# A change to a kernel

A Trainium2 kernel in raw Bass. Each change is traced through the code before it is run; then its result is given, and at the end why.

## The inputs

The reference program's inputs, by name, type and shape:

~~~text
x: float32 [2, 64, 64, 128]
L0_conv_w_qkv: float32 [128, 384]
L0_conv_pos_emb_h: float32 [127, 32]
L0_conv_pos_emb_w: float32 [127, 32]
L1_conv_w_in: float32 [128, 512]
L1_conv_conv_w: float32 [3, 3, 1, 256]
L1_conv_conv_b: float32 [256]
L1_conv_w_xproj: float32 [256, 40]
L1_conv_w_dt: float32 [8, 256]
L1_conv_b_dt: float32 [256]
L1_conv_A_log: float32 [256, 16]
L1_conv_D_param: float32 [256]
L1_conv_ln_w: float32 [256]
L1_conv_ln_b: float32 [256]
L1_conv_w_out: float32 [256, 128]
L2_attn_w_query: float32 [128, 128]
L2_attn_w_key: float32 [128, 128]
L2_attn_w_value: float32 [128, 128]
L2_ffn_sigma: float32 [16]
L2_ffn_phi: float32 [4096, 16]
L2_ffn_M_u: float32 [4, 3, 128, 128]
L2_ffn_M_phi_plus: float32 [4, 16, 128, 128]
L2_ffn_M_phi_minus: float32 [4, 16, 128, 128]
L2_ffn_log_weights: float32 [4]
L2_ffn_gumbel: float32 [4]
L3_attn_Wk: float32 [8, 64, 128]
L3_attn_Wq: float32 [8, 64, 128]
L3_attn_Wv: float32 [8, 128, 128]
L3_ffn_router_w: float32 [128, 8]
L3_ffn_router_b: float32 [8]
L3_ffn_expert_w: float32 [8, 128, 128]
L3_ffn_expert_b: float32 [8, 128]
~~~

## The kernel

This version passes the check below. Parts that the changes do not touch are left out, as marked.

~~~python
from contextlib import ExitStack
import concourse.bass as bass
from concourse import mybir
F32 = mybir.dt.float32
F32R = mybir.dt.float32r
ALU = mybir.AluOpType
ACT = mybir.ActivationFunctionType
AX = mybir.AxisListType
P = 128
BATCH = 2
SIDE = 64
L = SIDE * SIDE
TOK = BATCH * L
TW = 512
NT = TOK // TW
NTB = L // TW
KT = L // P
class Mem:
# ... lines 19 to 32 left out
    def sb(self, name, shape, dtype=F32):
        return self.stack.enter_context(self.nc.sbuf_tensor(f"{self.stage}_{name}", shape, dtype))
    def ps(self, name, shape, dtype=F32):
        return self.stack.enter_context(self.nc.psum_tensor(f"{self.stage}_ps_{name}", shape, dtype))
    def sem(self, name):
        self.held.append(self.stack.enter_context(self.nc.semaphore(f"{self.stage}_sem_{name}")))
        return self.held[-1]
# ... lines 40 to 43 left out
        self.eng, self.sem, self.n = eng, sem, 0
    def step(self, ins):
        self.n += 1
        ins.then_inc(self.sem, 1)
    def done(self):
        self.eng.wait_ge(self.sem, self.n)
    def link(self, ins):
        self.step(ins)
        self.done()
def group_norm(nc, stage, x, xn, group_mean, eps, addend=None, x_sum=None):
    with Mem(nc, stage) as m:
        xs = m.sb("x", [P, TOK])
# ... lines 56 to 88 left out
        def _(dve):
            own_chain = Chain(dve, own)
            dve.wait_ge(loaded, 16 * BATCH * (1 if more is None else 2))
            if more is not None:
                for b in range(BATCH):
                    part = slice(b * L, (b + 1) * L)
# ... lines 95 to 113 left out
            for b in range(BATCH):
                part = slice(b * L, (b + 1) * L)
# ... lines 116 to 125 left out
def layer_norm(nc, stage, x, xn, channel_mean, ident_in, eps):
    LOT = 4
    LOTS, COLS = NT // LOT, LOT * TW // P
    with Mem(nc, stage) as m:
        xs, xc, sq = m.sb("x", [P, TOK]), m.sb("centred", [P, TOK]), m.sb("square", [P, TOK])
        cm, ident = m.sb("channel_mean", [P, P]), m.sb("ident", [P, P])
# ... lines 132 to 138 left out
        def at(t):
            return slice(t * TW, (t + 1) * TW)
        @block.sync
        def _(sp):
            sp.dma_start(cm[:, :], channel_mean).then_inc(weights, 16)
            sp.dma_start(ident[:, :], ident_in).then_inc(weights, 16)
            for q in range(LOTS):
                part = slice(q * LOT * TW, (q + 1) * LOT * TW)
                sp.dma_start(xs[:, part], x[:, part]).then_inc(loaded[q], 16)
            for q in range(LOTS):
                part = slice(q * LOT * TW, (q + 1) * LOT * TW)
# ... lines 150 to 197 left out
        def _(dve):
# ... lines 199 to 202 left out
            def invert(q):
                dve.wait_ge(deviation, q + 1)
                dve.reciprocal(rstd[:, q, :], std[:, q, :]).then_inc(recip, 1)
            for t in range(NT):
# ... lines 207 to 209 left out
                dve.tensor_tensor(xc[:, at(t)], xs[:, at(t)], mean_ps[:, t % 2, :], ALU.subtract).then_inc(centred, 1)
                if t % LOT == 1 and t > LOT:
                    invert(t // LOT - 1)
# ... lines 213 to 215 left out
            invert(LOTS - 1)
# ... lines 217 to 219 left out
def bias_attention(nc, stage, xn, att, w_heads, emb_h, emb_w, cells_in, ident_in, sums, inverses):
    HEADS, D = 4, 32
    SCALE = 1.0 / float(D) ** 0.5
    QT, KC = TW // P, L // TW
    UNITS = QT * KC
    ITS = BATCH * HEADS
    GROUPS, NEAR = 4, 16
    SLOTS, LAG = 8, 3
# ... lines 228 to 244 stand in the diff
        xs = m.sb("xn", [P, L])
        w = m.sb("w", [P, 2 * P + D])
        raw_eh, raw_ew = m.sb("raw_emb_h", [P, 2 * SIDE - 1]), m.sb("raw_emb_w", [P, 2 * SIDE - 1])
# ... lines 248 to 253 stand in the diff
        r1 = m.sb("row_bias_shifted", [SIDE, TW])
        rh, rl = m.sb("row_bias_high", [SIDE, TW], F32R), m.sb("row_bias_low", [SIDE, TW], F32R)
        vv = m.sb("v_parts", [P, KT, P], F32R)
        mx64, mx = m.sb("max_by_row", [P, QT, SIDE]), m.sb("max", [P, QT])
        pt = m.sb("probs", [P, SLOTS, TW])
        ph, pl = m.sb("probs_high", [P, SLOTS, TW], F32R), m.sb("probs_low", [P, SLOTS, TW], F32R)
        dn, num, o32 = m.sb("weighed", [3 * D, TW]), m.sb("numerator", [D, TW]), m.sb("out", [D, TW])
# ... lines 261 to 267 stand in the diff
        ql_in = [m.sem("ql_in0"), m.sem("ql_in1")]
        scored, expd, weighed = m.sem("scored"), m.sem("expd"), m.sem("weighed")
        low_pool, low_dve = m.sem("low_pool"), m.sem("low_dve")
        emptied, summed, inverted, divided = m.sem("emptied"), m.sem("summed"), m.sem("inverted"), m.sem("divided")
        sum_out, sum_in, inverse_out, inverse_in, stored = (
            m.sem(n) for n in ("sum_out", "sum_in", "inverse_out", "inverse_in", "stored"))
        block = m.block()
        def f(ap):
            return ap.bitcast(F32)
        def scored_at(row, i): return row * KT + (i + 1 + 2 * KT)
        def expd_at(row, i): return row * KT + (i + 5)
        def weighed_at(row, i): return row * KT + (i + 1 + SLOTS)
        def wait_low(eng, row, i):
            if i % SLOTS == DVE_SLOT:
                eng.wait_ge(low_dve, row * ON_DVE + (i // SLOTS + 2))
            else:
                eng.wait_ge(low_pool, row * ON_POOL + (pool_tiles_before(i) + SLOTS))
        def wait_probs_free(eng, row, i):
            if i % SLOTS == DVE_SLOT:
                eng.wait_ge(low_dve, row * ON_DVE + (i // SLOTS + 1))
            else:
                eng.wait_ge(low_pool, row * ON_POOL + (pool_tiles_before(i) + 1))
        @block.sync
        def _(sp):
            for dst, src in ((raw_eh, emb_h), (raw_ew, emb_w), (ident, ident_in), (xs, cells_in)):
                sp.dma_start(dst[:], src).then_inc(const, 16)
            sp.wait_ge(tables_ok, 1)
            sp.dma_start(xs[:, :], xn[:, 0:L]).then_inc(image_in, 16)
            sp.dma_start(w[:, :], w_heads[0:P, :]).then_inc(w_in, 16)
            def copy_q(it):
# ... lines 298 to 307 stand in the diff
                    sp.dma_start(f(ql[rows, slot, :, :]), src.to_broadcast((rows.stop - rows.start, GROUPS, TW))).then_inc(ql_in[slot], 16)
            def copy_rows(it, j):
                row, slot = it * NTB + j, j % 2
                sp.wait_ge(shifted, row + 2)
                for g in range(GROUPS):
                    for first, part in ((D, rh), (D + NEAR, rl)):
                        sp.dma_start(f(ql[first:first + NEAR, slot, g, :]), f(part[g * NEAR:(g + 1) * NEAR, :])).then_inc(ql_in[slot], 16)
            def send_sums(row):
                sp.wait_ge(summed, row + 1)
                sp.dma_start(sums, dn[2 * D:2 * D + 1, :]).then_inc(sum_out, 16)
                sp.wait_ge(sum_out, row * 16 + 16)
                sp.dma_start(col[:, :], sums.rearrange("a (p c) -> (a p) c", c=QT)).then_inc(sum_in, 16)
            def spread_inverses(row):
                sp.wait_ge(inverted, row + 1)
# ... lines 322 to 330 stand in the diff
                row0 = it * NTB
                copy_common(it, 0)
                copy_rows(it, 0)
# ... lines 334 to 356 stand in the diff
            pe.sem_inc(scored, 2 * KT)
            pe.sem_inc(weighed, SLOTS)
# ... lines 359 to 416 stand in the diff
                if i == 0:
# ... lines 418 to 448 stand in the diff
                        weigh(it, j - 1, KT + i - LAG)
# ... lines 450 to 511 stand in the diff
            with pool.Fori(0, ITS * NTB) as row:
                for i in range(KT):
                    if i % SLOTS == DVE_SLOT:
                        continue
                    slot = i % SLOTS
                    pool.wait_ge(expd, expd_at(row, i))
                    pool.wait_ge(weighed, weighed_at(row, i - SLOTS))
                    pool.tensor_tensor(pl[:, slot, :], pt[:, slot, :], f(ph[:, slot, :]), ALU.subtract).then_inc(low_pool, 1)
        @block.vector
        def _(dve):
            dve.sem_inc(low_dve, 1)
            dve.sem_inc(emptied, 2)
            dve.sem_inc(divided, 1)
            dve.sem_inc(max_taken, 2)
            dve.sem_inc(shifted, 1)
            for s in ql_in:
                dve.sem_inc(s, 1)
            dve.memset(f(vv[:, :, 2 * D:P]), 1.0)
            dve.wait_ge(const, 64)
            for raw, parts in ((raw_eh, eh), (raw_ew, ew)):
# ... lines 532 to 534 left out
            for raw, parts in ((raw_eh, eh), (raw_ew, ew)):
# ... lines 536 to 539 left out
            dve.tensor_copy(k2[D:2 * D, :], xs[D:2 * D, :])
            dve.tensor_copy(k2[SIDE:P, :], xs[SIDE:P, :])
            dve.tensor_copy(km[SIDE:P, :], xs[SIDE:P, :]).then_inc(tables_ok, 1)
            chain = Chain(dve, own)
            def divide_first(row):
                o = ps[:, OUT0 + row % 2, :]
                dve.wait_ge(weighed, weighed_at(row, KT - 1))
                if row:
                    dve.wait_ge(sum_out, 16 * row)
                dve.wait_ge(emptied, row + 2)
                dve.tensor_copy(dn[:, :], o[0:3 * D, :]).then_inc(summed, 1)
                dve.wait_ge(summed, row + 1)
                dve.wait_ge(divided, row + 1)
                dve.tensor_tensor(num[:, :], dn[0:D, :], o[D:2 * D, :], ALU.add).then_inc(emptied, 1)
            def invert(row):
                dve.wait_ge(sum_in, 16 * (row + 1))
                if row:
                    dve.wait_ge(inverse_out, 16 * row)
                dve.reciprocal(rc[:, :], col[:, :]).then_inc(inverted, 1)
            def divide_last(row):
                dve.wait_ge(inverse_in, 16 * (row + 1))
                dve.wait_ge(emptied, row + 3)
                if row:
                    dve.wait_ge(stored, 16 * row)
# ... lines 564 to 581 stand in the diff
                dve.tensor_tensor(rl[:, :], r1[:, :], f(rh[:, :]), ALU.subtract).then_inc(shifted, 1)
            def take_low(row, i):
                slot = i % SLOTS
                dve.wait_ge(expd, expd_at(row, i))
                dve.wait_ge(weighed, weighed_at(row, i - SLOTS))
# ... lines 587 to 593 stand in the diff
                elif kind == "k":
                    ins = dve.scalar_tensor_tensor(k2[0:D, cols], bank[0:D, :], SCALE, f(km[0:D, cols]), ALU.mult, ALU.subtract)
                elif kind == "w":
                    if t == 0:
                        dve.wait_ge(qm_in, it * 32 + 32)
                    low, high = (q[SIDE:P, :].rearrange("p (x y) -> p y x", y=SIDE)[:, 8 * t:8 * t + 8, :] for q in (qc, qm))
# ... lines 600 to 639 stand in the diff
INNER_TILES, STATES, RANK, DIRS = 2, 16, 8, 4
W = 1024
CHUNKS = L // W
def in_chunks(steps):
    return steps.rearrange("p (q t) -> p q t", t=W)
def scan_order(image, direction):
    part, (step, _), base = list(image.ap[0]), image.ap[1], image.offset
# ... lines 647 to 650 left out
    last = base + (L - 1) * step
    strides = (SIDE, 1) if direction == 2 else (1, SIDE)
    return bass.AP(image.tensor, last, [part] + [[-s * step, SIDE] for s in strides])
def mamba_prepare(nc, stage, xn, gates, u_img, delta, du, bc, w_in, conv_w, conv_b, w_x, w_dt, b_dt, ident_in):
    PADW = SIDE + 2
    ROWS = TW // SIDE
    PE_CONV = NTB // 2
    plan = []
    for b in range(BATCH):
        for ct in range(INNER_TILES):
            plan += [(kind, b, ct, t) for kind in ("inner", "gate") for t in range(NTB)]
            plan += [("conv", b, ct, t) for t in range(PE_CONV)]
# ... lines 663 to 666 left out
    number = {job: n for n, job in enumerate(plan)}
    dve_jobs = [job for job in plan if job[0] in on_dve]
    act_jobs = []
    for job in plan:
        if job[0] not in on_dve:
# ... lines 672 to 677 left out
    with Mem(nc, stage) as m:
        xs, wi = m.sb("xn", [P, L]), m.sb("w_in", [P, 4 * P])
        cw, cb, bd = m.sb("conv_w", [P, INNER_TILES, 9]), m.sb("conv_b", [P, INNER_TILES]), m.sb("b_dt", [P, INNER_TILES])
        wx, wd, ident = m.sb("w_x", [P, INNER_TILES, 64 + RANK]), m.sb("w_dt", [RANK, INNER_TILES * P]), m.sb("ident", [P, P])
# ... lines 682 to 685 left out
        s, e, ln = m.sb("step", [P, L]), m.sb("exp", [P, L]), m.sb("log", [P, L])
        one = m.sb("one", [P, 1])
# ... lines 688 to 690 left out
        ps = m.ps("all", [P, 8, TW])
# ... lines 692 to 740 left out
        def _(pe):
            pe.wait_ge(const, 112)
            pe.wait_ge(diagonals, 18)
            for n, (kind, b, ct, t) in enumerate(plan):
                if n >= 8:
                    before = plan[n - 8]
# ... lines 747 to 750 left out
                cols, bank = slice(t * TW, (t + 1) * TW), ps[:, n % 8, :]
# ... lines 752 to 755 left out
                elif kind == "conv":
                    pe.wait_ge(act_taken, act_number["inner", b, ct, last] + 1)
                    for tap in range(9):
                        src = padded[:, ROWS * t + tap // 3:ROWS * t + tap // 3 + ROWS, tap % 3:tap % 3 + SIDE]
# ... lines 760 to 772 left out
        def _(act):
            act.wait_ge(const, 112)
            act.wait_ge(border, 1)
            for kind, b, ct, t in act_jobs:
                g = b * INNER_TILES + ct
                cols = slice(t * TW, (t + 1) * TW)
                if kind == "conv" and t >= PE_CONV:
                    act.wait_ge(convolved, (g - 1) * PE_CONV + t + 1)
                    bank = cv[:, t % 2, :]
# ... lines 782 to 877 left out
def mamba_scan(nc, stage, delta, du, bc, ys, a_log, pick_in, ident_in):
    UNITS = DIRS * STATES
    GROUPS = BATCH * INNER_TILES
    BACK = UNITS - 3 * STATES
# ... lines 882 to 885 left out
        raw_pick, pick, ident = m.sb("raw_pick", [64, 32]), m.sb("pick", [64, 32], F32R), m.sb("ident", [P, P])
# ... lines 887 to 898 left out
        weighed, summed, y_taken, stored = m.sem("weighed"), m.sem("summed"), m.sem("y_taken"), m.sem("stored")
# ... lines 900 to 902 left out
        def weighed_at(u0, u): return u0 + (u + 1 + BACK)
# ... lines 904 to 1055 left out
        xs = m.sb("x", [P, L])
# ... lines 1057 to 1176 left out
    SCALE = float(P) ** -0.5
    QT, KC = TW // P, L // TW
    UNITS = QT * KC
    BLOCKS = BATCH * NTB
    JOBS = 3 * NTB
    SLOTS = 8
    with Mem(nc, stage) as m:
        xs = m.sb("xn", [P, L])
        w = m.sb("w", [P, 3, P])
        ident, ones = m.sb("ident", [P, P]), m.sb("ones", [P, P])
        raw_first, first = m.sb("raw_first", [P, P]), m.sb("first", [P, P], F32R)
        qh, ql = m.sb("q_high", [P, L], F32R), m.sb("q_low", [P, L], F32R)
# ... lines 1189 to 1191 left out
        mx8, mx = m.sb("max_chunks", [P, QT, KC]), m.sb("max", [P, QT])
        mxw = m.sb("max_wide", [P, QT, P])
        shift = m.sb("shift", [P, 2, TW], F32R)
        pt = m.sb("probs", [P, SLOTS, TW])
        acc = m.sb("probs_sum", [P, 2, TW])
        inv, res, o = m.sb("inverse", [P, TW]), m.sb("x", [P, 2, TW]), m.sb("out", [P, 2, TW])
        ps = m.ps("all", [P, 8, TW])
        MAX0, OUT0, SUM = 3, 5, 7
        const, first_ok, ones_ok, entered = m.sem("const"), m.sem("first_ok"), m.sem("ones_ok"), m.sem("entered")
        image_in, filled, copied, taken, own = m.sem("image_in"), m.sem("filled"), m.sem("copied"), m.sem("taken"), m.sem("own")
        fetched = m.sem("fetched")
        max_filled, max_taken, wide_ok = m.sem("max_filled"), m.sem("max_taken"), m.sem("wide_ok")
        turned, shifted = m.sem("turned"), m.sem("shifted")
        scored, expd, weighed, added = m.sem("scored"), m.sem("expd"), m.sem("weighed"), m.sem("added")
        summed, inverted, scaled, done = m.sem("summed"), m.sem("inverted"), m.sem("scaled"), m.sem("done")
# ... lines 1207 to 1209 left out
        def f(ap):
            return ap.bitcast(F32)
# ... lines 1212 to 1255 left out
                def max_unit(row, u, head=False):
                    if u == 0:
                        pe.wait_ge(fetched, row + 1)
                    if u >= 2 or not head:
                        pe.wait_ge(max_taken, row * UNITS + (u - 1))
                    at = slice(u // KC * P, (u // KC + 1) * P)
                    keys = slice(u % KC * TW, (u % KC + 1) * TW)
                    pe.matmul(ps[:, MAX0 + u % 2, :], qn[:, at], kh[:, keys], start=True, stop=True).then_inc(max_filled, 1)
                def turn(row):
                    pe.wait_ge(wide_ok, row + 1)
                    for k in range(QT):
                        ins = pe.matmul(ps[:, MAX0, k * P:(k + 1) * P], mxw[:, k, :], ident[:, :], start=True, stop=True)
                    ins.then_inc(turned, 1)
                def score(row, queries, slot, i, head=False):
                    if i == 0:
                        pe.wait_ge(shifted, row + 1)
                    if i >= 3:
                        pe.wait_ge(expd, row * KT + (i - 2))
                    elif i < 2 and not head:
                        pe.wait_ge(expd, row * KT + (i - 1))
                    bank, keys = ps[:, i % 3, :], slice(i * P, (i + 1) * P)
                    pe.matmul(bank, first[:, :], shift[:, slot, :], start=True, stop=False)
                    pe.matmul(bank, kh[:, keys], qh[:, queries], start=False, stop=False)
                    pe.matmul(bank, kh[:, keys], ql[:, queries], start=False, stop=False)
                    pe.matmul(bank, kl[:, keys], qh[:, queries], start=False, stop=True).then_inc(scored, 1)
# ... lines 1281 to 1284 left out
                def attend(row, start, slot, head=False, tail=False):
                    queries, following = bass.ds(start, TW), bass.ds(start + TW, TW)
                    unit = 0
                    for i in range(KT):
                        if i == 2 and not head:
                            finish(row - 1, 1 - slot)
                        if not tail:
                            while unit < UNITS and unit < (i - 4) * 1.6:
                                max_unit(row + 1, unit)
                                unit += 1
                            if i == KT - 5:
                                turn(row + 1)
                        if i + 2 < KT:
                            score(row, queries, slot, i + 2)
                        elif not tail and i == KT - 2:
                            score(row + 1, following, 1 - slot, 0)
                        pe.wait_ge(expd, row * KT + (i + 1))
                        if i == 0:
                            pe.wait_ge(scaled, row + 1)
                        pe.matmul(ps[:, OUT0 + slot, :], v[:, i, :], pt[:, i % SLOTS, :], start=(i == 0), stop=(i == KT - 1)).then_inc(weighed, 1)
                    if tail:
                        finish(row, slot)
                    else:
                        score(row + 1, following, 1 - slot, 1)
# ... lines 1309 to 1407 left out
RANGES = 4
def spectral_prepare(nc, stage, xn, x, y0, u_tok, scales, logits_in, gumbel_in, sigma_in, m_u, ident_in, exchange_in, rank_in):
    TAPS, K = 3, 16
    with Mem(nc, stage) as m:
        pad = TAPS - 1
        xs = m.sb("xn", [P, BATCH, L + pad])
        y = m.sb("y", [P, TOK])
        ident, mu, mr = m.sb("ident", [P, P]), m.sb("m_u", [P, 4, TAPS * P]), m.sb("m_range", [P, RANGES, TAPS * P])
        ut, exchange = m.sb("u_tok", [P, TOK]), m.sb("exchange", [P, P])
        flipped, reversed_ok = m.sem("flipped"), m.sem("reversed_ok")
        z, e4, soft, hard, key, rank = (m.sb(n, [P, 4]) for n in ("logits", "exp", "soft", "hard", "key", "rank"))
# ... lines 1419 to 1422 left out
        shifted, expd, rooted = m.sem("shifted"), m.sem("expd"), m.sem("rooted")
        turned, copied, ranged, auto, added, stored, scales_ok = (
            m.sem(n) for n in ("turned", "copied", "ranged", "auto", "added", "stored", "scales_ok"))
# ... lines 1426 to 1518 left out
def spectral(nc, stage, u_tok, y0, y_out, scales_in, phi, m_phi):
    K, HALF = 16, L // 2
    CW = 256
# ... lines 1522 to 1538 left out
        ps = m.ps("all", [P, 6, TW])
# ... lines 1540 to 1545 left out
        def f(ap):
            return ap.bitcast(F32)
# ... lines 1548 to 1691 left out
        xs, res = m.sb("xn", [P, TOK]), m.sb("x", [P, TOK])
        ident, wks, wvs = m.sb("ident", [P, P]), m.sb("wk", [P, H * KQ]), m.sb("wv", [P, H * P])
# ... lines 1694 to 1702 left out
        loaded, turned, copied, grammed = (m.sem(n) for n in ("loaded", "turned", "copied", "grammed"))
# ... lines 1704 to 1780 left out
        xs, res = m.sb("xn", [P, TOK]), m.sb("x", [P, TOK])
        ident, rw, ew = m.sb("ident", [P, P]), m.sb("router_w", [P, E]), m.sb("expert_w", [P, E * P])
# ... lines 1783 to 1786 left out
        rest, hit, key, gate = (m.sb(n, [P, BLK, E]) for n in ("rest", "hit", "key", "gate"))
# ... lines 1788 to 1793 left out
        logits, gated, shifted, expd, mixed, turned, accd, turned_ok = (
            m.sem(n) for n in ("logits", "gated", "shifted", "expd", "mixed", "turned", "accd", "turned_ok"))
# ... lines 1796 to 1887 left out
        return nc.dram_tensor(name, shape, F32, kind="Internal").ap()
# ... lines 1889 to 1934 left out
    first = np.zeros((P, P), np.float32)
    first[0] = 1
# ... lines 1937 to 1945 left out
        "w_heads": np.concatenate(heads, 0), "emb_h": np.tile(i["L0_conv_pos_emb_h"].T, (4, 1)), "emb_w": np.tile(i["L0_conv_pos_emb_w"].T, (4, 1)),
        "w_in": i["L1_conv_w_in"], "conv_w": tiles(i["L1_conv_conv_w"].reshape(9, 2 * P).T), "conv_b": i["L1_conv_conv_b"].reshape(2, P).T,
# ... lines 1948 to 1971 left out
~~~

## The check

Each version is built for the chip and then run in the instruction-level simulator with its race detector on. The run must end, and the outputs must be finite and agree with the reference within bounds. A version can fail by a data race, a semaphore race, a deadlock, NaN or inf, wrong values, a read of memory that it has not written, or a refusal by the build. The simulator fills memory that was never written with NaN and refuses most reads of bytes that still belong to an earlier tile. The race detector takes semaphore waits and drains, with what follows from them, as order. Queue order serves between TensorE's matmuls and transposes, except in the row-tile case below; on another engine it does not order a compute instruction's write after an earlier compute instruction's read, whatever the distance. It also counts as data races, when nothing orders them, two engines on one PSUM bank and 32-partition quadrant, reads included; two matmuls from different row tiles of one tiling mode into one bank and quadrant; and two Pool instructions in which different Q7 cores both read or both write the same 16 partitions, the cores being counted from each operand's start partition. A wait on an engine's compute instruction covers its earlier compute instructions. Most reads of SBUF or PSUM bytes last written under another tensor's name are refused, padding included.

## Change 1, to the kernel above

~~~diff
--- before.py
+++ after.py
@@ -228,17 +228,34 @@
     DVE_SLOT = 5
     ON_DVE = KT // SLOTS
     ON_POOL = KT - ON_DVE
-    RATE = 1.28
-    jobs = [(kind, t) for kind in ("q", "k", "h", "w") for t in range(NTB)] + [("v", 0), ("v", 1)]
-    JOBS = len(jobs)
+    EARLY, READY = 12, 19
+    LAST = slice(L - TW, L)
+    plan = [(0, "q", 0), (0, "q", 1), (1, "q", 2), (2, "q", 3), (2, "q", 4), (3, "q", 5), (4, "q", 6), (4, "q", 7),
+            (5, "k", 7), (6, "k", 0), (7, "k", 1), (7, "w", 0), (8, "w", 1), (9, "w", 2), (9, "w", 3), (10, "w", 4),
+            (11, "w", 5), (11, "w", 6), (12, "w", 7), (13, "k", 2), (13, "h", 0), (14, "k", 3), (15, "h", 1), (15, "h", 2),
+            (16, "h", 3), (17, "h", 4), (17, "h", 5), (18, "k", 4), (19, "h", 6), (19, "h", 7), (22, "k", 5), (26, "k", 6),
+            (27, "v", 0), (KT, "v", 1)]
+    jobs = [(kind, t) for _, kind, t in plan]
+    place = [(3, 4, 7)[n % 3] if n < 11 else (3, 4, 5, 7)[n % 4] if n < 19 else (5, 7)[n % 2] for n in range(len(plan))]
     number = {job: n for n, job in enumerate(jobs)}
-    split_too = [job for job in jobs if job[0] != "h"]
-    SPLITS = len(split_too)
+    for kind, t, bank in (("k", 5, 5), ("k", 6, 5), ("v", 0, 7), ("v", 1, 5)):
+        place[number[kind, t]] = bank
+    before = [max((k for k in range(n) if place[k] == place[n]), default=None) for n in range(len(plan))]
+    JOBS, SPLITS = len(jobs), sum(kind != "h" for kind, _ in jobs)
+    FIRST_KEYS = (7, 0, 1, 2, 3, 4, 5, 6)
+    FIRST_UNITS = {14: 3, 15: 3, 16: 3, 17: 3, 18: 3, 19: 3, 20: 2, 21: 1, 23: 2, 24: 2, 25: 1, 27: 3, 28: 3}
     QL_LOADS = 16 * (2 + 2 * GROUPS)
-    BANKS = (0, 1, 2, 7)
-    MAX0, OUT0, TURNED_BIAS = 3, 5, 7
-    def splits_before(n):
-        return sum(job[0] != "h" for job in jobs[:n])
+    MAX0, OUT0, TURNED = 3, 5, 7
+    def splits(n):
+        return sum(kind != "h" for kind, _ in jobs[:n])
+    def units(row_in_head, i):
+        part = []
+        if row_in_head + 1 < NTB:
+            done, to_do = (EARLY, UNITS - EARLY) if row_in_head else (0, UNITS)
+            part += [(row_in_head + 1, done + u) for u in range(to_do) if u * READY // to_do == i]
+        if row_in_head + 2 < NTB and i >= KT - EARLY:
+            part.append((row_in_head + 2, i - (KT - EARLY)))
+        return part
     def pool_tiles_before(i):
         return sum(k % SLOTS != DVE_SLOT for k in range(i))
     with Mem(nc, stage) as m:
@@ -248,6 +265,7 @@
         eh, ew = m.sb("emb_h", [P, 2 * SIDE], F32R), m.sb("emb_w", [P, 2 * SIDE], F32R)
         ident = m.sb("ident", [P, P])
         km, k2 = m.sb("k_high_and_column", [P, L], F32R), m.sb("k_low_and_cell", [P, L], F32R)
+        q_last, k_last, k2_last = (m.sb(n, [P, TW], F32R) for n in ("q_of_last", "k_high_of_last", "k_low_of_last"))
         qm, qc = m.sb("q_and_column_bias", [P, L], F32R), m.sb("q_parts", [P, L], F32R)
         ql = m.sb("q_and_row_bias", [P, 2, GROUPS, TW], F32R)
         r32 = m.sb("row_bias", [SIDE, L])
@@ -261,7 +279,7 @@
         col, rc, wide = m.sb("sums", [P, QT]), m.sb("inverse", [P, QT]), m.sb("inverse_wide", [D, TW])
         ps = m.ps("all", [P, 8, TW])
         const, parts_ok, tables_ok = m.sem("const"), m.sem("parts_ok"), m.sem("tables_ok")
-        image_in, w_in, qm_in = m.sem("image_in"), m.sem("w_in"), m.sem("qm_in")
+        image_in, w_in, qm_in, last_in = m.sem("image_in"), m.sem("w_in"), m.sem("qm_in"), m.sem("last_in")
         filled, copied, split = m.sem("filled"), m.sem("copied"), m.sem("split")
         max_filled, max_taken, max_ok = m.sem("max_filled"), m.sem("max_taken"), m.sem("max_ok")
         bias_turned, turned, own, shifted = m.sem("bias_turned"), m.sem("turned"), m.sem("own"), m.sem("shifted")
@@ -298,10 +316,16 @@
                 sp.wait_ge(split, it * SPLITS + NTB)
                 sp.dma_start(f(qm[0:D, :]), f(qc[0:D, :])).then_inc(qm_in, 16)
                 sp.dma_start(f(qm[D:2 * D, :]), f(qc[2 * D:3 * D, :])).then_inc(qm_in, 16)
+            def copy_last(it):
+                sp.wait_ge(copied, (it + 1) * JOBS)
+                sp.wait_ge(split, (it + 1) * SPLITS)
+                sp.wait_ge(scored, scored_at(it * NTB, -1))
+                for dst, src in ((q_last, qm), (k_last, km), (k2_last, k2)):
+                    sp.dma_start(f(dst[:, :]), f(src[:, LAST])).then_inc(last_in, 16)
             def copy_common(it, j):
                 row, slot, cols = it * NTB + j, j % 2, slice(j * TW, (j + 1) * TW)
                 if j == 0:
-                    sp.wait_ge(split, it * SPLITS + 3 * NTB)
+                    sp.wait_ge(split, it * SPLITS + splits(number["w", NTB - 1] + 1))
                 sp.wait_ge(scored, scored_at(row, -1 - KT))
                 for rows in (slice(0, D), slice(SIDE, P)):
                     src = f(qc[rows, cols]).rearrange("p (a t) -> p a t", a=1)
@@ -322,9 +346,10 @@
                 sp.dma_start(inverses.rearrange("a (p c) -> (a p) c", c=QT), rc[:, :]).then_inc(inverse_out, 16)
                 sp.wait_ge(inverse_out, row * 16 + 16)
                 sp.dma_start(wide[:, :], inverses.to_broadcast((D, TW))).then_inc(inverse_in, 16)
-            def store(it, j):
+            def store(row):
+                it, j = row // NTB, row % NTB
                 b, h = it // HEADS, it % HEADS
-                sp.wait_ge(divided, it * NTB + j + 2)
+                sp.wait_ge(divided, row + 2)
                 sp.dma_start(att[h * D:(h + 1) * D, b * L + j * TW:b * L + (j + 1) * TW], o32[:, :]).then_inc(stored, 16)
             copy_q(0)
             for it in range(ITS):
@@ -334,23 +359,24 @@
                 for j in range(NTB):
                     if j + 1 < NTB:
                         copy_common(it, j + 1)
-                    if j >= 1:
+                    elif it + 1 < ITS:
+                        copy_q(it + 1)
+                    if row0 + j >= 1:
                         send_sums(row0 + j - 1)
                         spread_inverses(row0 + j - 1)
-                        store(it, j - 1)
-                    elif it + 1 < ITS:
-                        b, h = (it + 1) // HEADS, (it + 1) % HEADS
-                        sp.wait_ge(filled, (it + 1) * JOBS)
-                        if h == 0:
+                        store(row0 + j - 1)
+                    if j == 1:
+                        copy_last(it)
+                        if it + 1 < ITS:
+                            b, h = (it + 1) // HEADS, (it + 1) % HEADS
+                            sp.wait_ge(filled, (it + 1) * JOBS)
                             sp.dma_start(xs[:, :], xn[:, b * L:(b + 1) * L]).then_inc(image_in, 16)
-                        sp.dma_start(w[:, :], w_heads[h * P:(h + 1) * P, :]).then_inc(w_in, 16)
+                            sp.dma_start(w[:, :], w_heads[h * P:(h + 1) * P, :]).then_inc(w_in, 16)
                     if j + 1 < NTB:
                         copy_rows(it, j + 1)
-                send_sums(row0 + NTB - 1)
-                if it + 1 < ITS:
-                    copy_q(it + 1)
-                spread_inverses(row0 + NTB - 1)
-                store(it, NTB - 1)
+            send_sums(ITS * NTB - 1)
+            spread_inverses(ITS * NTB - 1)
+            store(ITS * NTB - 1)
             sp.wait_ge(stored, 16 * ITS * NTB)
         @block.tensor
         def _(pe):
@@ -359,58 +385,65 @@
             pe.wait_ge(const, 64)
             pe.wait_ge(parts_ok, 1)
             pe.wait_ge(tables_ok, 1)
-            def bank_free(it, n):
-                if n < len(BANKS):
-                    if n == 0:
-                        pe.wait_ge(expd, expd_at(it * NTB, -1))
-                    return
-                pe.wait_ge(copied, it * JOBS + (n - 3))
-                if splits_before(n - 3) > splits_before(n - 4):
-                    pe.wait_ge(split, it * SPLITS + splits_before(n - 3))
-            def prepare(it):
-                pe.wait_ge(w_in, it * 16 + 16)
-                for n, (kind, t) in enumerate(jobs):
-                    if kind == "v":
-                        break
-                    bank_free(it, n)
-                    o = ps[:, BANKS[n % 4], :]
-                    if kind in ("q", "k"):
-                        part = 0 if kind == "q" else 1
-                        ins = pe.matmul(o, w[:, part * P:(part + 1) * P], xs[:, t * TW:(t + 1) * TW], start=True, stop=True)
-                    else:
-                        if n == number["h", 0]:
-                            pe.wait_ge(split, it * SPLITS + NTB)
-                        for k in range(8):
-                            x = 8 * t + k
-                            if kind == "h":
-                                table, moving = eh, qc[:, x * SIDE:(x + 1) * SIDE]
-                            else:
-                                table, moving = ew, qc[:, :].rearrange("d (x y) -> d y x", y=SIDE)[:, x, :]
-                            ins = pe.matmul(o[0:SIDE, k * SIDE:(k + 1) * SIDE], table[:, SIDE - 1 - x:2 * SIDE - 1 - x], moving, start=True, stop=True)
-                    ins.then_inc(filled, 1)
-                pe.wait_ge(copied, it * JOBS + number["v", 0])
-                pe.wait_ge(split, it * SPLITS + splits_before(number["v", 0]))
-                pe.wait_ge(qm_in, it * 32 + 32)
-            def project_v(it, t):
+            def made(it, off, n):
+                pe.wait_ge(copied, it * JOBS + (off * JOBS + n))
+                pe.wait_ge(split, it * SPLITS + (off * SPLITS + splits(n)))
+            def job(it, off, n):
+                kind, t = jobs[n]
+                if before[n] is not None:
+                    made(it, off, before[n] + 1)
+                elif off:
+                    pe.wait_ge(shifted, it * NTB + (NTB + 1))
+                    pe.wait_ge(emptied, it * NTB + (NTB + 1))
+                if n == 0:
+                    pe.wait_ge(w_in, it * 16 + (off * 16 + 16))
+                    pe.wait_ge(image_in, it * 16 + (off * 16 + 16))
+                o = ps[:, place[n], :]
+                if kind in ("q", "k"):
+                    part = 0 if kind == "q" else 1
+                    ins = pe.matmul(o, w[:, part * P:(part + 1) * P], xs[:, t * TW:(t + 1) * TW], start=True, stop=True)
+                else:
+                    made(it, off, number["q", NTB - 1] + 1)
+                    for k in range(8):
+                        x = 8 * t + k
+                        if kind == "h":
+                            table, moving = eh, qc[:, x * SIDE:(x + 1) * SIDE]
+                        else:
+                            table, moving = ew, qc[:, :].rearrange("d (x y) -> d y x", y=SIDE)[:, x, :]
+                        ins = pe.matmul(o[0:SIDE, k * SIDE:(k + 1) * SIDE], table[:, SIDE - 1 - x:2 * SIDE - 1 - x], moving, start=True, stop=True)
+                ins.then_inc(filled, 1)
+            def project_v(it, off, t):
                 half, k = t // (KT // 2), t % (KT // 2)
-                ins = pe.matmul(ps[:, half, k * D:(k + 1) * D], xs[:, t * P:(t + 1) * P], w[:, 2 * P:2 * P + D], start=True, stop=True)
+                n = number["v", half]
+                if k == 0:
+                    made(it, off, before[n] + 1)
+                ins = pe.matmul(ps[:, place[n], k * D:(k + 1) * D], xs[:, t * P:(t + 1) * P], w[:, 2 * P:2 * P + D], start=True, stop=True)
                 if k == KT // 2 - 1:
                     ins.then_inc(filled, 1)
             def max_unit(row, j, u):
-                if u == 0:
-                    pe.wait_ge(shifted, row + 1)
                 pe.wait_ge(max_taken, row * UNITS + (u + 1))
                 at, keys = slice(j * TW + u // KC * P, j * TW + (u // KC + 1) * P), slice(u % KC * TW, (u % KC + 1) * TW)
                 pe.matmul(ps[:, MAX0 + u % 2, :], qm[:, at], km[:, keys], start=True, stop=True).then_inc(max_filled, 1)
+            def first_unit(it, off, u):
+                chunk = FIRST_KEYS[u // QT]
+                if u == 0:
+                    made(it, off, number["w", NTB - 1] + 1)
+                    pe.wait_ge(qm_in, it * 32 + (off * 32 + 32))
+                if u % QT == 0:
+                    made(it, off, number["k", chunk] + 1)
+                pe.wait_ge(max_taken, it * (NTB * UNITS) + (off * NTB * UNITS + u + 1))
+                at, keys = slice(u % QT * P, (u % QT + 1) * P), slice(chunk * TW, (chunk + 1) * TW)
+                pe.matmul(ps[:, MAX0 + u % 2, :], qm[:, at], km[:, keys], start=True, stop=True).then_inc(max_filled, 1)
             def turn_bias(row, j):
+                pe.wait_ge(shifted, row + 1)
                 for k in range(QT):
                     at = slice(j * TW + k * P, j * TW + (k + 1) * P)
-                    ins = pe.matmul(ps[:, TURNED_BIAS, k * SIDE:(k + 1) * SIDE], r32[:, at], ident[0:SIDE, 0:SIDE], start=True, stop=True)
+                    ins = pe.matmul(ps[:, TURNED, k * SIDE:(k + 1) * SIDE], r32[:, at], ident[0:SIDE, 0:SIDE], start=True, stop=True)
                 ins.then_inc(bias_turned, 1)
             def turn(row):
                 pe.wait_ge(max_ok, row + 1)
                 for k in range(QT):
-                    ins = pe.matmul(ps[0:SIDE, MAX0, k * P:(k + 1) * P], mx[:, k:k + 1].to_broadcast((P, SIDE)), ident[:, :], start=True, stop=True)
+                    ins = pe.matmul(ps[0:SIDE, TURNED, k * P:(k + 1) * P], mx[:, k:k + 1].to_broadcast((P, SIDE)), ident[:, :], start=True, stop=True)
                 ins.then_inc(turned, 1)
             def score(it, j, i):
                 row, slot = it * NTB + j, j % 2
@@ -418,31 +451,54 @@
                     pe.wait_ge(ql_in[slot], it * (QL_LOADS * NTB // 2) + ((j // 2 + 1) * QL_LOADS + 1))
                 pe.wait_ge(expd, expd_at(row, i - 2 if i < 2 else i - 3))
                 o, keys, queries = ps[:, i % 3, :], slice(i * P, (i + 1) * P), slice(j * TW, (j + 1) * TW)
-                pe.matmul(o, km[:, keys], qm[:, queries], start=True, stop=False)
-                pe.matmul(o, k2[:, keys], ql[:, slot, i // (KT // GROUPS), :], start=False, stop=True).then_inc(scored, 1)
+                one, two, q_side = km[:, keys], k2[:, keys], qm[:, queries]
+                if j == NTB - 1:
+                    if i == 0:
+                        pe.wait_ge(last_in, it * 48 + 48)
+                    q_side = q_last[:, :]
+                    if i >= KT - TW // P:
+                        keys = slice(i * P - LAST.start, (i + 1) * P - LAST.start)
+                        one, two = k_last[:, keys], k2_last[:, keys]
+                pe.matmul(o, one, q_side, start=True, stop=False)
+                pe.matmul(o, two, ql[:, slot, i // (KT // GROUPS), :], start=False, stop=True).then_inc(scored, 1)
             def weigh(it, j, i):
                 row = it * NTB + j
                 wait_low(pe, row, i)
                 if i == 0:
                     pe.wait_ge(emptied, row + 1)
+                if j == 0 and i in (0, KT // 2):
+                    made(it, 0, number["v", 2 * i // KT] + 1)
                 o = ps[:, OUT0 + j % 2, :]
                 pe.matmul(o, vv[:, i, :], ph[:, i % SLOTS, :], start=(i == 0), stop=False)
                 pe.matmul(o, vv[:, i, :], pl[:, i % SLOTS, :], start=False, stop=(i == KT - 1)).then_inc(weighed, 1)
-            def attend(it, j):
-                row, unit = it * NTB + j, 0
+            def attend(it, j, following):
+                row = it * NTB + j
+                first_done = 0
                 for i in range(KT):
+                    for block_of, u in units(j, i):
+                        max_unit(it * NTB + block_of, block_of, u)
                     if j + 1 < NTB:
-                        while unit < UNITS and unit < (i + 1) * RATE:
-                            max_unit(row + 1, j + 1, unit)
-                            unit += 1
                         if i == 4:
                             turn_bias(row + 1, j + 1)
-                        if i == 26:
+                        if i == READY:
                             turn(row + 1)
                     if i + 2 < KT:
                         score(it, j, i + 2)
                     elif j + 1 < NTB:
                         score(it, j + 1, i + 2 - KT)
+                    if following:
+                        for n, (tile, kind, t) in enumerate(plan):
+                            if tile == i and kind != "v":
+                                job(it, 1, n)
+                        if 20 <= i < 28:
+                            for t in range(2):
+                                project_v(it, 1, 2 * (i - 20) + t)
+                        for u in range(FIRST_UNITS.get(i, 0)):
+                            first_unit(it, 1, first_done)
+                            first_done += 1
+                        if i == 28:
+                            made(it, 1, number["v", 0] + 1)
+                            turn_bias(it * NTB + NTB, 0)
                     if i >= LAG:
                         weigh(it, j, i - LAG)
                     elif j:
@@ -450,62 +506,84 @@
                 if j == NTB - 1:
                     for i in range(KT - LAG, KT):
                         weigh(it, j, i)
-            def attend_all(it):
-                row0 = it * NTB
-                turn_bias(row0, 0)
-                for u in range(UNITS):
-                    max_unit(row0, 0, u)
-                    project_v(it, u)
-                turn(row0)
-                pe.wait_ge(copied, it * JOBS + JOBS)
-                pe.wait_ge(split, it * SPLITS + SPLITS)
-                for i in range(2):
-                    score(it, 0, i)
+                    if following:
+                        start(it, 1)
+            def start(it, off):
+                row = it * NTB + off * NTB
+                turn(row)
+                for t in range(KT // 2, KT):
+                    project_v(it, off, t)
+                made(it, off, number["k", 6] + 1)
+                if off:
+                    for i in range(2):
+                        score(it + 1, 0, i)
+                else:
+                    for i in range(2):
+                        score(it, 0, i)
+            for n, (kind, t) in enumerate(jobs):
+                if kind != "v":
+                    job(0, 0, n)
+            for u in range(UNITS):
+                first_unit(0, 0, u)
+                if u < KT // 2:
+                    project_v(0, 0, u)
+            made(0, 0, number["v", 0] + 1)
+            turn_bias(0, 0)
+            start(0, 0)
+            with pe.Fori(0, ITS - 1) as it:
                 for j in range(NTB):
-                    attend(it, j)
-            with pe.Fori(0, BATCH) as b:
-                with pe.Fori(0, HEADS) as h:
-                    it = b * HEADS + h
-                    pe.wait_ge(image_in, b * 16 + 16)
-                    prepare(it)
-                    attend_all(it)
+                    attend(it, j, j == NTB - 1)
+            for j in range(NTB):
+                attend(ITS - 1, j, False)
         @block.scalar
         def _(act):
             act.sem_inc(expd, 4)
-            def prepare(it):
-                for n, (kind, t) in enumerate(jobs):
-                    cols, bank = slice(t * TW, (t + 1) * TW), ps[:, BANKS[n % 4], :]
-                    act.wait_ge(filled, it * JOBS + (n + 1))
-                    if kind == "q":
-                        if t == 0:
-                            for s in ql_in:
-                                act.wait_ge(s, it * (QL_LOADS * NTB // 2) + 1)
-                        ins = act.activation(qc[:, cols], bank, ACT.Copy)
-                    elif kind == "k":
-                        ins = act.activation(km[0:SIDE, cols], bank[0:SIDE, :], ACT.Copy, scale=SCALE)
-                    elif kind == "h":
-                        if t == 0:
-                            act.wait_ge(shifted, it * NTB + 1)
-                        ins = act.activation(r32[:, cols], bank[0:SIDE, :], ACT.Copy)
-                    elif kind == "w":
-                        dst = qm[SIDE:P, :].rearrange("p (x y) -> p y x", y=SIDE)[:, 8 * t:8 * t + 8, :]
-                        ins = act.activation(dst, bank[0:SIDE, :].rearrange("p (y x) -> p y x", x=SIDE), ACT.Copy)
-                    else:
-                        if t == 0:
-                            act.wait_ge(weighed, weighed_at(it * NTB, -1))
-                        t0 = t * KT // 2
-                        ins = act.activation(vv[:, t0:t0 + KT // 2, 0:D], ps[:, t, :].rearrange("p (t d) -> p t d", d=D), ACT.Copy)
-                    ins.then_inc(copied, 1)
-            with act.Fori(0, ITS) as it:
-                prepare(it)
-                with act.Fori(0, NTB) as j:
-                    row = it * NTB + j
-                    for i in range(KT):
-                        act.wait_ge(scored, scored_at(row, i))
-                        wait_probs_free(act, row, i)
-                        act.activation(pt[:, i % SLOTS, :], ps[:, i % 3, :], ACT.Exp)
-                        act.wait_ge(weighed, weighed_at(row, i - SLOTS))
-                        act.activation(ph[:, i % SLOTS, :], ps[:, i % 3, :], ACT.Exp).then_inc(expd, 1)
+            def take(it, off, n):
+                kind, t = jobs[n]
+                cols, bank = slice(t * TW, (t + 1) * TW), ps[:, place[n], :]
+                act.wait_ge(filled, it * JOBS + (off * JOBS + n + 1))
+                if kind == "q":
+                    if off and t == 0:
+                        for s in ql_in:
+                            act.wait_ge(s, it * (QL_LOADS * NTB // 2) + (QL_LOADS * NTB // 2 + 1))
+                    ins = act.activation(qc[:, cols], bank, ACT.Copy)
+                elif kind == "k":
+                    ins = act.activation(km[0:SIDE, cols], bank[0:SIDE, :], ACT.Copy, scale=SCALE)
+                elif kind == "h":
+                    if off and t == 0:
+                        act.wait_ge(shifted, it * NTB + (NTB + 1))
+                    ins = act.activation(r32[:, cols], bank[0:SIDE, :], ACT.Copy)
+                elif kind == "w":
+                    dst = qm[SIDE:P, :].rearrange("p (x y) -> p y x", y=SIDE)[:, 8 * t:8 * t + 8, :]
+                    ins = act.activation(dst, bank[0:SIDE, :].rearrange("p (y x) -> p y x", x=SIDE), ACT.Copy)
+                else:
+                    if off:
+                        act.wait_ge(weighed, weighed_at(it * NTB + (NTB - 1), KT // 2 - 1 if t == 0 else KT - 1))
+                    t0 = t * KT // 2
+                    ins = act.activation(vv[:, t0:t0 + KT // 2, 0:D], bank.rearrange("p (t d) -> p t d", d=D), ACT.Copy)
+                ins.then_inc(copied, 1)
+            def exponentials(row, i):
+                act.wait_ge(scored, scored_at(row, i))
+                wait_probs_free(act, row, i)
+                act.activation(pt[:, i % SLOTS, :], ps[:, i % 3, :], ACT.Exp)
+                act.wait_ge(weighed, weighed_at(row, i - SLOTS))
+                act.activation(ph[:, i % SLOTS, :], ps[:, i % 3, :], ACT.Exp).then_inc(expd, 1)
+            def block_of(row):
+                for i in range(KT):
+                    exponentials(row, i)
+            for n in range(JOBS):
+                take(0, 0, n)
+            with act.Fori(0, ITS - 1) as it:
+                with act.Fori(0, NTB - 1) as j:
+                    block_of(it * NTB + j)
+                for i in range(KT):
+                    exponentials(it * NTB + (NTB - 1), i)
+                    for n, (tile, kind, t) in enumerate(plan):
+                        if tile == i - 1:
+                            take(it, 1, n)
+                take(it, 1, number["v", 1])
+            with act.Fori((ITS - 1) * NTB, ITS * NTB) as row:
+                block_of(row)
         @block.gpsimd
         def _(pool):
             pool.sem_inc(low_pool, SLOTS - 1)
@@ -564,18 +642,19 @@
                 dve.tensor_tensor(o32[:, :], num[:, :], wide[:, :], ALU.mult).then_inc(divided, 1)
             def reduce_unit(row, u):
                 dve.wait_ge(max_filled, row * UNITS + (u + 1))
-                dst = mx64[:, u // KC, u % KC * (TW // SIDE):(u % KC + 1) * (TW // SIDE)]
+                tile, chunk = (u // KC, u % KC) if row % NTB else (u % QT, FIRST_KEYS[u // QT])
+                dst = mx64[:, tile, chunk * (TW // SIDE):(chunk + 1) * (TW // SIDE)]
                 dve.tensor_reduce(dst, ps[:, MAX0 + u % 2, :].rearrange("p (x y) -> p x y", y=SIDE), AX.X, ALU.max).then_inc(max_taken, 1)
             def take_maxima(row):
                 dve.wait_ge(max_taken, row * UNITS + UNITS + 2)
                 dve.wait_ge(bias_turned, row + 1)
-                turned_bias = ps[:, TURNED_BIAS, 0:QT * SIDE].rearrange("p (t x) -> p t x", x=SIDE)
+                turned_bias = ps[:, TURNED, 0:QT * SIDE].rearrange("p (t x) -> p t x", x=SIDE)
                 chain.link(dve.tensor_tensor(mx64[:, :, :], mx64[:, :, :], turned_bias, ALU.add))
                 dve.tensor_reduce(mx[:, :], mx64[:, :, :], AX.X, ALU.max).then_inc(max_ok, 1)
             def shift(row):
                 j = row % NTB
                 dve.wait_ge(turned, row + 1)
-                chain.link(dve.tensor_tensor(r1[:, :], r32[:, j * TW:(j + 1) * TW], ps[0:SIDE, MAX0, :], ALU.subtract))
+                chain.link(dve.tensor_tensor(r1[:, :], r32[:, j * TW:(j + 1) * TW], ps[0:SIDE, TURNED, :], ALU.subtract))
                 if row:
                     dve.wait_ge(ql_in[(row - 1) % 2], ((row - 1) // 2 + 1) * QL_LOADS + 1)
                 chain.link(dve.tensor_copy(rh[:, :], r1[:, :]))
@@ -587,7 +666,7 @@
                 dve.tensor_tensor(pl[:, slot, :], pt[:, slot, :], f(ph[:, slot, :]), ALU.subtract).then_inc(low_dve, 1)
             def split_job(it, kind, t):
                 n = number[kind, t]
-                cols, bank = slice(t * TW, (t + 1) * TW), ps[:, BANKS[n % 4], :]
+                cols, bank = slice(t * TW, (t + 1) * TW), ps[:, place[n], :]
                 dve.wait_ge(copied, it * JOBS + (n + 1))
                 if kind == "q":
                     ins = dve.tensor_tensor(qc[SIDE:P, cols], bank[SIDE:P, :], f(qc[SIDE:P, cols]), ALU.subtract)
@@ -600,40 +679,34 @@
                     ins = dve.tensor_tensor(low, bank[0:SIDE, :].rearrange("p (y x) -> p y x", x=SIDE), f(high), ALU.subtract)
                 else:
                     t0 = t * KT // 2
-                    ins = dve.tensor_tensor(vv[:, t0:t0 + KT // 2, D:2 * D], ps[:, t, :].rearrange("p (t d) -> p t d", d=D),
+                    ins = dve.tensor_tensor(vv[:, t0:t0 + KT // 2, D:2 * D], bank.rearrange("p (t d) -> p t d", d=D),
                                             f(vv[:, t0:t0 + KT // 2, 0:D]), ALU.subtract)
                 ins.then_inc(split, 1)
+            def head(it, tile_of_job):
+                work = [(tile_of_job(tile) + 2.2 + n / 100, split_job, it, kind, t) for n, (tile, kind, t) in enumerate(plan) if kind != "h"]
+                u = 0
+                for tile, count in FIRST_UNITS.items():
+                    for k in range(count):
+                        work.append((tile_of_job(tile) + 0.9 + k / 10, reduce_unit, it * NTB, u))
+                        u += 1
+                return work + [(tile_of_job(29.5), take_maxima, it * NTB), (tile_of_job(KT + 0.5), shift, it * NTB)]
+            def in_order(work):
+                for _, step, *at in sorted(work, key=lambda part: part[0]):
+                    step(*at)
+            in_order(head(0, lambda tile: tile))
             for it in range(ITS):
-                row0 = it * NTB
-                if it:
-                    divide_first(row0 - 1)
-                for t in range(NTB):
-                    split_job(it, "q", t)
-                if it:
-                    invert(row0 - 1)
-                for t in range(NTB):
-                    split_job(it, "k", t)
-                if it:
-                    divide_last(row0 - 1)
-                for t in range(NTB):
-                    split_job(it, "w", t)
-                for u in range(UNITS):
-                    reduce_unit(row0, u)
-                    if u == UNITS // 2 + 2:
-                        split_job(it, "v", 0)
-                take_maxima(row0)
-                split_job(it, "v", 1)
-                shift(row0)
                 for j in range(NTB):
-                    row = row0 + j
+                    row = it * NTB + j
                     work = [(i + 1.6, take_low, row, i) for i in range(DVE_SLOT, KT, SLOTS)]
-                    if j:
-                        work += [(3.3, divide_first, row - 1), (11.3, invert, row - 1), (18.3, divide_last, row - 1)]
+                    if row:
+                        work += [(3.3, divide_first, row - 1), (11.3, invert, row - 1), (16.3, divide_last, row - 1)]
+                    for i in range(KT):
+                        work += [(i + 0.8 + 0.05 * k, reduce_unit, it * NTB + block_of, u) for k, (block_of, u) in enumerate(units(j, i))]
                     if j + 1 < NTB:
-                        work += [(u / RATE, reduce_unit, row + 1, u) for u in range(UNITS)]
-                        work += [(26.01, take_maxima, row + 1), (26.4, shift, row + 1)]
-                    for _, step, *at in sorted(work, key=lambda part: part[0]):
-                        step(*at)
+                        work += [(READY + 0.1, take_maxima, row + 1), (READY + 0.3, shift, row + 1)]
+                    elif it + 1 < ITS:
+                        work += head(it + 1, lambda tile: tile)
+                    in_order(work)
             divide_first(ITS * NTB - 1)
             invert(ITS * NTB - 1)
             divide_last(ITS * NTB - 1)
~~~

### Trace

1. The hunks, in order.
   - Constants: `BANKS`, `RATE` and the old job order go. `plan`, `place`, `before`, `FIRST_KEYS`, `FIRST_UNITS` and `units` come in. Job banks are now 3, 4, 5 and 7.
   - SBUF: `q_last`, `k_last` and `k2_last`, each [128, 512] F32R. One new semaphore, `last_in`.
   - Sync: `copy_last`, a new `split` threshold in `copy_common`, and sends, stores and `copy_q` moved.
   - Tensor: `made`, `job`, `first_unit` and `start`. Next-head jobs run inside block 7, after a prologue for head 0. `turn` moves to bank 7.
   - Scalar: `take(it, off, n)` interleaved with exponentials.
   - Vector: `reduce_unit` indexing, banks in `split_job`, and `head(...)` sorted by keys.

2. Space. In bytes per partition: xn 16384, w 1152, raw tables 1016, eh and ew 1024, ident 512, km and k2 32768, the new three 6144, qm and qc 32768, ql 16384, r32 16384, r1/rh/rl 6144, vv 16384, maxima 1040, pt 16384, ph and pl 32768, dn/num/o32 6144, col/rc/wide 2080. The sum is 205480. The Trainium skill's SBUF page gives about 208 KiB usable, which is 212992 bytes, so the tensors fit.

3. Job numbers, counted from `plan`: q0..q7 are 0..7, k7 8, k0 9, k1 10, w0..w7 11..18, k2 19, h0 20, k3 21, h1 22, h2 23, h3 24, h4 25, h5 26, k4 27, h6 28, h7 29, k5 30, k6 31, v0 32, v1 33. Banks: n = 15 gives `(3, 4, 5, 7)[3]` = 7, n = 18 gives 5, n = 19 gives `(5, 7)[1]` = 7, n = 20 gives 5, and n = 21 gives 7. Hence `before[19]` = 15, `before[20]` = 18 and `before[21]` = 19.

4. Bank hand-over in block 7. Is bank 5 or 7 free when the next head's jobs take it? A first user with `off` waits `shifted >= it*8 + 9` and `emptied >= it*8 + 9`. `shifted` starts at 1, so 9 means shift(row 7) is done, which frees bank 7. It also means all maxima of row 7 were taken, which frees 3 and 4. `emptied` starts at 2, so 9 means divide_first(row 6) is done, which frees bank 5. Closed.

5. v1 sits in bank 5, and the next head's block 0 accumulates into bank 5. Does weigh(it+1, 0, 0) overtake DVE's split of v1? Its own `made` reaches only v0. However, block 0 issues `max_unit` first: u = 2 comes at i = 1 and waits for `max_taken` of row 1's unit 0. DVE reduces that unit after the whole `head` list, the v1 split included. ACT's read of v1 precedes the exponential that weigh needs. Closed by the `max_taken` wait.

6. The prologue on the tensor engine runs `for n, (kind, t) in enumerate(jobs): if kind != "v": job(0, 0, n)` to the end. Only then does it run `for u in range(UNITS): first_unit(0, 0, u)`. So no `max_filled` increment can happen until jobs 0..31 have all issued. Jobs gate on `made(it, off, before[n] + 1)`, which waits on both `copied` and `split`.

7. The prologue on the vector engine is `in_order(head(0, lambda tile: tile))`. Split keys are tile + 2.2 + n/100. Reduce keys are tile + 0.9 + k/10, from tile 14 on. The keys near tile 14:
   - w7 (n = 18): 12 + 2.2 + 0.18 = 14.38.
   - reduce_unit(0, 0): 14.90, then 15.00 and 15.10 for units 1 and 2.
   - k2 (n = 19): 13 + 2.2 + 0.19 = 15.39.
   
   So DVE performs splits 0..18 (19 increments of `split`). It then stands at `dve.wait_ge(max_filled, 0*UNITS + 1)` before it can reach k2's split.

8. Does the tensor engine get through its jobs without k2's split? Job 19 (k2) needs `split >= splits(16)` = 16, which is met. Job 20 (h0) needs `made(19)`, split 19, which is met by the first 19 splits. Job 21 (k3, bank 7) has `before` = 19 and needs `made(0, 0, 20)`: `copied >= 20` and `split >= splits(20)`. No h job is among jobs 0..19, so `splits(20)` = 20. The twentieth `split` increment is k2's, and DVE issues it only after reduce_unit(0, 0..2).

9. The cycle, then: PE at job 21 waits for split 20. DVE at reduce_unit(0, 0) waits for max_filled 1. PE increments `max_filled` only in `first_unit` or `max_unit`, after job 31. Could a pre-increment break it? The initial increments in the printed blocks are `scored`, `weighed`, `expd`, `low_pool`, `low_dve`, `emptied`, `divided`, `max_taken`, `shifted` and `ql_in`. Neither `max_filled` nor `split` is among them. The table code in the left-out lines precedes this and has no evident part in either count, since `copy_q(0)` relies on `split` starting at 0. ACT cannot help: it takes jobs in order and stops at `filled >= 22`. Nothing moves any more.

10. Are the earlier steps of DVE reachable, or does something else stop first? w0's split waits `qm_in >= 32`. `copy_q(0)` sends that after split 8, and the q splits (keys 2.2 to 6.27) come before every other DVE step. So DVE does reach 14.90. Up to there, jobs rotate over banks under `made`, so ACT and DVE reads precede the PE rewrite. ACT's write of `qc` precedes DVE's through `copied`. No race is found on the way.

11. A second cycle of the same kind. take_maxima has key 29.5, and v0's split has key 27 + 2.2 + 0.32 = 29.52. take_maxima(0) waits for `bias_turned`, but `turn_bias(0, 0)` follows `made(0, 0, number["v", 0] + 1)`, which needs split 25, that is v0's. The same order stands in block 7 (`if i == 28: made(...)`). Even without the first cycle this one stops the kernel.

12. A further place. w jobs now precede h jobs, and w's split writes `qc[SIDE:P]` while h jobs read `qc[:, ...]` over all 128 partitions. h0 waits for split 19, which includes w7, so it reads rewritten rows. This is ordered, so it is not a race. Whether the values are harmed depends on `eh` in left-out lines. It would only show after the hang.

13. Ranking. The wait cycle between job 21 and reduce_unit(0, 0) lies in the prologue of head 0 and holds on every schedule, since both queues are in order. The take_maxima cycle comes next, then a possible wrong h bias. The forecast is a deadlock: the run of `bias_attention` stops in its first head with split = 19 and max_filled = 0.

Verdict before the run: it deadlocks (chance of passing: 2 in 100).

### Result

The version deadlocked.

~~~text
DeadlockException: Deadlock detected!
simulate(): machine quiescent with 33 timeline(s) still parked — deadlock:
  core 0 I-168: parked on SemWait { wait: SyncWait { sync_type: semaphore, id: 127, ant_name: Some("l0_sem_shifted"), wait_mode: sem_ge_imm, wait_value: Some(2), wait_reg: None }, receive_overhead_ns: 0 }
  core 0 I-1817: parked on SemWait { wait: SyncWait { sync_type: semaphore, id: 120, ant_name: Some("l0_sem_split"), wait_mode: sem_ge_imm, wait_value: Some(20), wait_reg: None }, receive_overhead_ns: 29 }
  core 0 I-7946: parked on SemWait { wait: SyncWait { sync_type: semaphore, id: 118, ant_name: Some("l0_sem_filled"), wait_mode: sem_ge_imm, wait_value: Some(22), wait_reg: None }, receive_overhead_ns: 8 }
[cut]
~~~

## Trying a fix

Steps 7 to 9 hold: split 20 is PE at k3, filled 22 ACT, shifted 2 Sync. Block 7 repeats that order and step 11's. Also, job 0 awaits emptied for row 6 before its last weighs, and w splits likely spoil h input. DVE must follow PE.

~~~diff
--- before.py
+++ after.py
@@ -232,7 +232,7 @@
     LAST = slice(L - TW, L)
     plan = [(0, "q", 0), (0, "q", 1), (1, "q", 2), (2, "q", 3), (2, "q", 4), (3, "q", 5), (4, "q", 6), (4, "q", 7),
-            (5, "k", 7), (6, "k", 0), (7, "k", 1), (7, "w", 0), (8, "w", 1), (9, "w", 2), (9, "w", 3), (10, "w", 4),
-            (11, "w", 5), (11, "w", 6), (12, "w", 7), (13, "k", 2), (13, "h", 0), (14, "k", 3), (15, "h", 1), (15, "h", 2),
-            (16, "h", 3), (17, "h", 4), (17, "h", 5), (18, "k", 4), (19, "h", 6), (19, "h", 7), (22, "k", 5), (26, "k", 6),
+            (5, "h", 0), (5, "h", 1), (6, "h", 2), (6, "h", 3), (7, "h", 4), (7, "h", 5), (8, "h", 6), (8, "h", 7),
+            (9, "w", 0), (9, "w", 1), (10, "w", 2), (10, "w", 3), (11, "w", 4), (11, "w", 5), (12, "w", 6), (12, "w", 7),
+            (13, "k", 7), (13, "k", 0), (14, "k", 1), (15, "k", 2), (16, "k", 3), (18, "k", 4), (22, "k", 5), (26, "k", 6),
             (27, "v", 0), (KT, "v", 1)]
     jobs = [(kind, t) for _, kind, t in plan]
@@ -395,5 +395,6 @@
                 elif off:
                     pe.wait_ge(shifted, it * NTB + (NTB + 1))
-                    pe.wait_ge(emptied, it * NTB + (NTB + 1))
+                    if place[n] == OUT0:
+                        pe.wait_ge(emptied, it * NTB + (NTB + 1))
                 if n == 0:
                     pe.wait_ge(w_in, it * 16 + (off * 16 + 16))
@@ -684,9 +685,9 @@
                 ins.then_inc(split, 1)
             def head(it, tile_of_job):
-                work = [(tile_of_job(tile) + 2.2 + n / 100, split_job, it, kind, t) for n, (tile, kind, t) in enumerate(plan) if kind != "h"]
+                work = [(tile_of_job(tile) + 0.5 + n / 100, split_job, it, kind, t) for n, (tile, kind, t) in enumerate(plan) if kind != "h"]
                 u = 0
                 for tile, count in FIRST_UNITS.items():
                     for k in range(count):
-                        work.append((tile_of_job(tile) + 0.9 + k / 10, reduce_unit, it * NTB, u))
+                        work.append((tile + 0.9 + k / 10, reduce_unit, it * NTB, u))
                         u += 1
                 return work + [(tile_of_job(29.5), take_maxima, it * NTB), (tile_of_job(KT + 0.5), shift, it * NTB)]
@@ -694,5 +695,5 @@
                 for _, step, *at in sorted(work, key=lambda part: part[0]):
                     step(*at)
-            in_order(head(0, lambda tile: tile))
+            in_order(head(0, lambda tile: tile - KT if tile < KT - 5 else tile))
             for it in range(ITS):
                 for j in range(NTB):
~~~

The prologue now splits all q, w and k jobs before its first maximum; in block 7 a tile's splits precede its maxima, and v0's precedes take_maxima. Only bank 5's first job awaits emptied. All h matmuls precede any w split. Banks 3 and 4 end at w1, covered by w7's wait. Space is unchanged. The reordered plan and left-out code could still hide a race. Chance of passing: 77 in 100.

The patched version passed the check.

The pass confirms that the wait cycles of the failing version are gone (not run on a chip). The patch cures the fault; its `plan`, key, prologue and `OUT0` hunks were not tested alone, so the run does not show that the cycles needed the new `plan`. It gives up the change's order of w before h, and k7 and k0 to k3 come later. That "w splits likely spoil h input" was a guess at left-out `eh` lines, and the run does not settle it. The printed lines show no other place to mend.

## Why change 1 failed

A queue stops at an unmet wait, so an awaited step must not stand behind work that needs a later step of the waiter; this comes from the code and message. Before the change, both engines finished the q, k and w work before any maximum. The same rule covers `emptied` in block 7. The Trainium skill's TensorE page gives VectorE's queue as strict FIFO and says that matmuls stay in program order, and its hangs page names unsatisfiable waits, so a chip would hang too (not run).

The trace in hindsight. Steps 6 to 9 decided it. Step 11's second cycle is real by the code (29.5 before 29.52, not run alone); in the patched version v0's split has key 27.82. Step 4 checked only that banks are free. It missed that job 0 in block 7 waits `emptied` for `divide_first` of row 6, whose last `weigh` PE issues later, at i = 2: another cycle (not run alone), removed by the `OUT0` test in `job`. Step 9 rested partly on left-out table lines, and the parked values bear it out. Step 12's doubt stays open, since the patched version puts every h job before the w jobs.

To carry over. When a change re-sorts one engine's work by numeric keys while another engine issues the matching work in its own loop, merge the two orders by hand and check, at each wait, that the awaited increment is not queued behind work that needs a later step of the waiter.
